# A change to a kernel

A Trainium2 kernel in Tile for eight cores. Each change is traced through the code before it is run; then its result is given, and at the end why.

## The inputs

From the reference program:

~~~python
kernel_name = 'mk_xattn_ffn_d2_seqx_r4_cdb3c2'
~~~

The reference program's inputs, by name, type and shape, before any split over the cores:

~~~text
x: bfloat16 [32, 128, 1024]
ctx_4096: bfloat16 [32, 128, 1024]
L0_ffn_W_base: bfloat16 [1024, 1024]
L0_ffn_b_base: bfloat16 [1024]
L0_ffn_W_router: bfloat16 [8, 1024]
L0_ffn_A_stack: bfloat16 [8, 16, 1024]
L0_ffn_B_stack: bfloat16 [8, 1024, 16]
L1_xattn_Wq: bfloat16 [128, 128]
L1_xattn_bq: bfloat16 [128]
L1_xattn_Wk: bfloat16 [128, 128]
L1_xattn_bk: bfloat16 [128]
L1_xattn_Wv: bfloat16 [128, 128]
L1_xattn_bv: bfloat16 [128]
L1_xattn_Wo: bfloat16 [128, 128]
L1_xattn_bo: bfloat16 [128]
L1_ffn_A: bfloat16 [4, 16, 1024]
L1_ffn_B: bfloat16 [4, 1024, 16]
L1_ffn_Wr: bfloat16 [4, 1024]
~~~

## The kernel

This version passes the check below.

~~~python
import numpy as np
import ml_dtypes
import concourse.bass as bass
import concourse.tile as tile
from concourse import mybir
from concourse.libnrt import PhysicalAddress, get_dma_mask_from_physical, logical_to_physical_core_id
F32 = mybir.dt.float32
BF = mybir.dt.bfloat16
ALU = mybir.AluOpType
ACT = mybir.ActivationFunctionType
AX = mybir.AxisListType
NB = 4
NBC = 2
NEG = -1.0e30
OFFSET = [0.0, 20.0, 40.0, 60.0]
def input_shard_spec():
    s = ("core_a", "core_b", "hbm")
    return {"x": (s, None, None), "ctx_4096": (s, None, None)}
def _dft_tables():
    l = np.arange(128)
    f, fi, h = np.arange(65), np.arange(1, 64), np.arange(64) + 0.5
    def c(ff):
        return np.cos(2 * np.pi * np.outer(ff, l) / 128)
    def s(ff):
        return -np.sin(2 * np.pi * np.outer(ff, l) / 128)
    def clamp(m):
        m = m.copy()
        m[:, 127] -= m.sum(1)
        return m
    w = np.full((65, 1), 2.0)
    w[0] = w[64] = 1.0
    re = np.vstack([w * c(f), 2 * c(fi)]) / 128
    im = np.vstack([2 * s(f), -2 * s(fi)]) / 128
    ro = np.vstack([c(h), c(h)]) / 128
    io = np.vstack([s(h), -s(h)]) / 128
    mb = np.vstack([c(f), s(fi)]).T
    mb[127, 0] += 128
    rc = re.copy()
    rc[0] = 0
    return [
        np.vstack([c(f), s(fi)]).T, mb, np.vstack([s(f), c(fi)]).T,
        clamp(np.vstack([c(h), s(h)])).T, clamp(np.vstack([s(h), c(h)])).T,
        np.vstack([c(h), s(h)]).T, rc, -im, 0.5 * re, 0.5 * im, ro, io, np.eye(128),
    ]
def _tables():
    dft = np.concatenate(_dft_tables(), axis=1)
    p = np.arange(128)
    h, t = p // 16, p % 16
    sel = np.zeros((128, 16, 128))
    for i in range(16):
        sel[:, i, :] = (t[:, None] == i) & (h[:, None] == p[None, :] // 16)
    key = np.arange(32)
    mask = np.where((key[None] >= t[:, None]) & (key[None] <= t[:, None] + 15), 0.0, NEG)
    hm = ((h % 4)[:, None] == np.arange(4)[None]).astype(float)
    og = (p[:, None] // 32 == np.arange(4)[None]).astype(float)
    rest = np.concatenate([sel.reshape(128, -1), mask, hm, og], axis=1)
    return dft.astype(ml_dtypes.bfloat16), rest.astype(ml_dtypes.bfloat16)
def kernel(tc, ins, outs):
    nc = tc.nc
    out = outs[0]
    V, S, G, T = nc.vector, nc.scalar, nc.gpsimd, nc.tensor
    dft_np, rest_np = _tables()
    dft_d = nc.inline_tensor(dft_np, name="dft_tab")
    rest_d = nc.inline_tensor(rest_np, name="rest_tab")
    zero_d = nc.inline_tensor(np.zeros((128, 4096), ml_dtypes.bfloat16), name="zero_tab")
    from contextlib import ExitStack
    es = ExitStack()
    with es:
        cst = es.enter_context(tc.tile_pool(name="cst", bufs=1))
        psA_pool = es.enter_context(tc.tile_pool(name="psA", bufs=6, space=bass.MemoryType.PSUM))
        psB_pool = es.enter_context(tc.tile_pool(name="psB", bufs=2, space=bass.MemoryType.PSUM))
        sm = es.enter_context(tc.tile_pool(name="sm", bufs=3))
        def psA():
            return psA_pool.tile([128, 512], F32, name="psA", tag="psA")
        def psB():
            return psB_pool.tile([128, 512], F32, name="psB", tag="psB")
        def psBb():
            return psB_pool.tile([128, 1024], BF, name="psBb", tag="psB")
        xs, cs = [], []
        dft = cst.tile([128, 13 * 128], BF, name="dft")
        rest = cst.tile([128, 2088], BF, name="rest")
        for b in range(NB):
            xb = cst.tile([128, 1024], BF, name=f"x{b}")
            cb = cst.tile([128, 1040], BF, name=f"c{b}")
            xs.append(xb)
            cs.append(cb)
        nc.sync.dma_start(out=xs[0][:], in_=ins["x"][0])
        nc.sync.dma_start(out=dft[:], in_=dft_d[:])
        nc.sync.dma_start(out=cs[0][:, 8:1032], in_=ins["ctx_4096"][0])
        nc.sync.dma_start(out=xs[1][:], in_=ins["x"][1])
        nc.sync.dma_start(out=cs[1][:, 8:1032], in_=ins["ctx_4096"][1])
        for b in range(NB):
            G.memset(cs[b][:, 0:8], 0.0)
            G.memset(cs[b][:, 1032:1040], 0.0)
        MA, MB, MD, MBo, MDo, MEo, MG1, MG2, MGe1, MGe2, MGo1, MGo2, ID = [
            dft[:, i * 128:(i + 1) * 128] for i in range(13)]
        NS = 3
        kps = [cst.tile([128, 1040], BF, name=f"kp{i}") for i in range(NB)]
        ptbd = [cst.tile([128, 8, 4, 128], BF, name=f"ptbd{i}") for i in range(NS)]
        vz = [cst.tile([128, 8, 8, 32], BF, name=f"vz{i}") for i in range(NS)]
        slots = [0]
        for i in range(NB):
            G.memset(kps[i][:, 0:8], 0.0)
            G.memset(kps[i][:, 1032:1040], 0.0)
        sums = {}
        recv = [nc.dram_tensor(f"recv_buf{b}", [8, 128, 1024], BF) for b in range(NB)]
        bqko = cst.tile([128, 4], BF, name="bqko")
        brow = cst.tile([128, 1024], BF, name="brow")
        bvraw = cst.tile([1, 128], BF, name="bvraw")
        mhalf = cst.tile([128, 1], F32, name="mhalf")
        V.memset(mhalf[:], -0.5)
        A0T = cst.tile([128, 8, 136], BF, name="A0T")
        WbT = cst.tile([128, 8, 1024], BF, name="WbT")
        B0T = cst.tile([128, 1024], BF, name="B0T")
        A1T = cst.tile([128, 8, 68], BF, name="A1T")
        B1T = cst.tile([64, 1024], BF, name="B1T")
        wT = cst.tile([128, 4, 128], BF, name="wT")
        bia = cst.tile([128, 3], F32, name="bia")
        vedge = cst.tile([1, 2, 4, 32], BF, name="vedge")
        hmf = cst.tile([128, 4], F32, name="hmf")
        wk = es.enter_context(tc.tile_pool(name="wk", bufs=2))
        A0raw = wk.tile([128, 1024], BF, name="A0raw", tag="wt")
        A1raw = wk.tile([68, 1024], BF, name="A1raw", tag="wt")
        W0raw = wk.tile([8, 1024], BF, name="W0raw", tag="P", bufs=3)
        B0raw = wk.tile([128, 8, 8, 16], BF, name="B0raw", tag="cw", bufs=2)
        B1raw = wk.tile([128, 8, 4, 16], BF, name="B1raw", tag="rex", bufs=2)
        wqkvo = wk.tile([128, 4, 128], BF, name="wqkvo", tag="o")
        Wbraw = [ptbd[NS - 2 + i][:].rearrange("p a b c -> p (a b c)").rearrange("p (n d) -> p n d", n=4) for i in range(2)]
        nc.sync.dma_start(out=A0raw[:], in_=ins["L0_ffn_A_stack"].rearrange("e r d -> (e r) d"))
        nc.sync.dma_start(out=W0raw[:], in_=ins["L0_ffn_W_router"][:, :])
        for i in range(2):
            nc.sync.dma_start(out=Wbraw[i], in_=ins["L0_ffn_W_base"][i * 512:(i + 1) * 512, :].rearrange("(n p) d -> p n d", p=128))
        bb = ins["L0_ffn_b_base"].rearrange("(a d) -> a d", a=1)
        nc.sync.dma_start(out=brow[:], in_=bass.AP(bb.tensor, bb.offset, [[0, 128], [1, 1024]]))
        for e in range(8):
            nc.sync.dma_start(out=B0raw[:, :, e, :], in_=ins["L0_ffn_B_stack"][e].rearrange("(n p) r -> p n r", p=128))
        nc.sync.dma_start(out=xs[2][:], in_=ins["x"][2])
        nc.sync.dma_start(out=cs[2][:, 8:1032], in_=ins["ctx_4096"][2])
        nc.sync.dma_start(out=rest[:], in_=rest_d[:])
        for i, n in enumerate(["q", "k", "v", "o"]):
            nc.sync.dma_start(out=wqkvo[:, i, :], in_=ins["L1_xattn_W" + n][:, :])
        for i, n in enumerate(["q", "k", "o", "v"]):
            nc.sync.dma_start(out=bqko[:, i:i + 1], in_=ins["L1_xattn_b" + n].rearrange("(d a) -> d a", a=1))
        nc.sync.dma_start(out=bvraw[:], in_=ins["L1_xattn_bv"].rearrange("(a d) -> a d", a=1))
        nc.sync.dma_start(out=A1raw[0:64, :], in_=ins["L1_ffn_A"].rearrange("e r d -> (e r) d"))
        nc.sync.dma_start(out=A1raw[64:68, :], in_=ins["L1_ffn_Wr"][:, :])
        for e in range(4):
            nc.sync.dma_start(out=B1raw[:, :, e, :], in_=ins["L1_ffn_B"][e].rearrange("(n p) r -> p n r", p=128))
        nc.sync.dma_start(out=xs[3][:], in_=ins["x"][3])
        nc.sync.dma_start(out=cs[3][:, 8:1032], in_=ins["ctx_4096"][3])
        def windows(t, hf):
            a = t[:, hf * 512:hf * 512 + 512]
            return bass.AP(a.tensor, a.offset, [list(a.ap[0]), [16, 32], [1, 32]])
        V.memset(vedge[:], 0.0)
        V.memset(vedge[:, 0, 0, 0:8], -1.0)
        V.memset(vedge[:, 1, 3, 24:32], -1.0)
        sel = rest[:, 0:2048].rearrange("p (t c) -> p t c", t=16)
        mask = rest[:, 2048:2080]
        og = rest[:, 2084:2088]
        def tr(ps, src, m):
            T.transpose(ps, src, ID[:m, :m])
        def weights():
            yield 1.0
            pst = psBb()
            for n in range(8):
                tr(pst[:, n * 128:(n + 1) * 128], A0raw[:, n * 128:(n + 1) * 128], 128)
            S.copy(A0T[:, :, 0:128], pst[:].rearrange("p (n c) -> p n c", n=8))
            yield 1.0
            pst = psBb()
            for n in range(8):
                tr(pst[:, n * 8:(n + 1) * 8], W0raw[:, n * 128:(n + 1) * 128], 8)
            S.copy(A0T[:, :, 128:136], pst[:, 0:64].rearrange("p (n c) -> p n c", n=8))
            for d in range(8):
                yield 1.0
                pst = psBb()
                for n in range(8):
                    tr(pst[:, n * 128:(n + 1) * 128], Wbraw[n // 4][:, n % 4, d * 128:(d + 1) * 128], 128)
                S.copy(WbT[:, d, :], pst[:])
            yield 1.0
            pst = psBb()
            for n in range(8):
                tr(pst[:, n * 128:(n + 1) * 128], B0raw[:, n, :, :].rearrange("p e r -> p (e r)"), 128)
            S.copy(B0T[:], pst[:])
            for i in range(NS):
                nc.sync.dma_start(out=vz[i][:].rearrange("p a b c -> p (a b c)"), in_=zero_d[:, 0:2048])
                nc.sync.dma_start(out=ptbd[i][:].rearrange("p a b c -> p (a b c)"), in_=zero_d[:, 0:4096])
            yield 1.0
            pst = psBb()
            for n in range(4):
                tr(pst[:, n * 128:(n + 1) * 128], wqkvo[:, n, :], 128)
            S.copy(wT[:], pst[:, 0:512].rearrange("p (n c) -> p n c", n=4))
            S.mul(bia[:, 0:1], bqko[:, 0:1], 0.25)
            S.copy(bia[:, 1:2], bqko[:, 1:2])
            V.tensor_copy(hmf[:], rest[:, 2080:2084])
            pso = psB()
            T.matmul(pso[:, 0:1], wT[:, 3, :], bqko[:, 3:4], start=True, stop=False)
            T.matmul(pso[:, 0:1], ID, bqko[:, 2:3], start=False, stop=True)
            V.tensor_copy(bia[:, 2:3], pso[:, 0:1])
            yield 1.0
            cm = sm.tile([128, 1], F32, name="cm")
            V.tensor_reduce(cm[0:68, :], A1raw[:], AX.X, ALU.add)
            V.tensor_scalar(cm[0:68, :], cm[0:68, :], 1.0 / 1024, None, ALU.mult)
            V.tensor_scalar(A1raw[:], A1raw[:], cm[0:68, 0:1], None, ALU.subtract)
            pst = psBb()
            for n in range(8):
                tr(pst[:, n * 68:(n + 1) * 68], A1raw[:, n * 128:(n + 1) * 128], 68)
            S.copy(A1T[:], pst[:, 0:544].rearrange("p (n c) -> p n c", n=8))
            yield 1.0
            pst = psBb()
            for n in range(8):
                tr(pst[0:64, n * 128:(n + 1) * 128], B1raw[:, n, :, :].rearrange("p e r -> p (e r)"), 128)
            S.copy(B1T[:], pst[0:64, :])
        def cols(j):
            return slice(j * 512, (j + 1) * 512)
        def mm(ps, lhsT, rhs, j, start, stop):
            T.matmul(ps[:], lhsT, rhs[:, cols(j)], start=start, stop=stop)
        def layernorm(src, dst):
            st = sm.tile([128, 2, 6], F32, name="st")
            mv = sm.tile([128, 2], F32, name="mv")
            rs = sm.tile([128, 1], F32, name="rs")
            for j in range(2):
                V.bn_stats(out=st[:, j, :], in_=src[:, j * 512:(j + 1) * 512])
            V.bn_aggr(out=mv[:], in_=st[:])
            G.tensor_scalar(rs[:], mv[:, 1:2], 1e-5, None, ALU.add)
            G.tensor_tensor(rs[:], rs[:], mhalf[:], ALU.pow)
            V.tensor_scalar(dst, src, mv[:, 0:1], rs[:, 0:1], ALU.subtract, ALU.mult)
        def pool_stats(src, sx):
            sq = wk.tile([128, 1024], BF, name="sq", tag="xn")
            s2 = sm.tile([128, 1], F32, name="s2")
            mv = sm.tile([128, 1], F32, name="mv1")
            t = sm.tile([128, 1], F32, name="t1")
            rs = sm.tile([128, 1], F32, name="rs")
            S.activation(sq[:], src, ACT.Square, accum_out=s2[:])
            G.tensor_scalar(mv[:], sx[:, 0:1], sx[:, 1:2], 1.0 / 1024, ALU.add, ALU.mult)
            G.tensor_scalar(t[:], mv[:], mv[:, 0:1], 1e-5, ALU.mult, ALU.subtract)
            G.tensor_scalar(t[:], s2[:], 1.0 / 1024, t[:, 0:1], ALU.mult, ALU.subtract)
            G.tensor_tensor(rs[:], t[:], mhalf[:], ALU.pow)
            return mv, rs
        def l0_attn(b):
            x, c = xs[b], cs[b][:, 8:1032]
            xn = wk.tile([128, 1024], BF, name="xn")
            layernorm(x[:], xn[:])
            yield 3.5
            sp = []
            for i, m in enumerate((MB, MD, MBo, MDo)):
                t = wk.tile([128, 1024], BF, name=f"sp{i}")
                for j in range(2):
                    p = psA()
                    mm(p, m, c, j, True, True)
                    S.copy(t[:, cols(j)], p[:])
                sp.append(t)
                yield 1.1
            Bt, Dt, Bo, Do = sp
            wt = wk.tile([128, 1024], BF, name="wt")
            st = []
            for j in range(2):
                pr = []
                p = psA()
                mm(p, MA, xn, j, True, True)
                for i, t in enumerate((Bt, Dt)):
                    q = wk.tile([128, 512], BF, name=f"pr{i}")
                    V.tensor_tensor(q[:], p[:], t[:, cols(j)], ALU.mult)
                    pr.append(q)
                cor = psA()
                for k in range(4):
                    sl = slice(k * 128, (k + 1) * 128)
                    T.matmul(cor[:, sl], pr[0][:, sl], MG1, start=True, stop=False)
                    T.matmul(cor[:, sl], pr[1][:, sl], MG2, start=False, stop=True)
                co = wk.tile([128, 4, 128], F32, name="corS")
                S.copy(co[:], cor[:].rearrange("p (k t) -> p k t", k=4))
                top = sm.tile([128, 4, 8], F32, name="top")
                for k in range(4):
                    V.max(out=top[:, k, :], in_=co[:, k, :])
                st.append((co, top))
                yield 2.6
            ws = []
            for j in range(2):
                co, top = st[j]
                cr = wk.tile([128, 4, 128], F32, name="cr")
                sh = wk.tile([128, 4, 128], F32, name="sh")
                e = wk.tile([128, 4, 128], BF, name="e")
                w = wk.tile([128, 4, 128], BF, name="w")
                v9 = sm.tile([128, 4], F32, name="v9")
                ssum = sm.tile([128, 4], F32, name="ssum")
                rsum = sm.tile([128, 4], F32, name="rsum")
                G.tensor_tensor(sh[:], co[:], top[:, :, 0:1].broadcast_to([128, 4, 128]), ALU.subtract)
                S.activation(e[:], sh[:], ACT.Exp)
                for k in range(4):
                    V.match_replace(out=cr[:, k, :], in_to_replace=top[:, k, :], in_values=co[:, k, :], imm_value=-3.0e38)
                V.tensor_reduce(v9[:], cr[:], AX.X, ALU.max)
                for k in range(4):
                    V.scalar_tensor_tensor(w[:, k, :], co[:, k, :], v9[:, k:k + 1], e[:, k, :], ALU.is_ge, ALU.mult, accum_out=ssum[:, k:k + 1])
                V.reciprocal(rsum[:], ssum[:])
                G.tensor_tensor(w[:], w[:], rsum[:].unsqueeze(2).broadcast_to([128, 4, 128]), ALU.mult)
                ws.append(w)
                yield 3.0
            for j in range(2):
                pt = psBb()
                for k in range(4):
                    tr(pt[:, k * 128:(k + 1) * 128], ws[j][:, k, :], 128)
                S.copy(wt[:, cols(j)], pt[:, 0:512])
                yield 1.0
            for j in range(2):
                prs = []
                for m, ts in ((MA, (Bt, Dt)), (MEo, (Bo, Do))):
                    p = psA()
                    mm(p, m, wt, j, True, True)
                    for t in ts:
                        q = wk.tile([128, 512], BF, name=f"pw{len(prs)}")
                        V.tensor_tensor(q[:], p[:], t[:, cols(j)], ALU.mult)
                        prs.append(q)
                    yield 1.2
                p = psA()
                for i, m in enumerate((MGe1, MGe2, MGo1, MGo2)):
                    T.matmul(p[:], m, prs[i][:], start=(i == 0), stop=False)
                mm(p, ID, x, j, False, True)
                S.copy(x[:, cols(j)], p[:])
                yield 2.0
        def transpose_x(xn):
            pt = psBb()
            for k in range(8):
                tr(pt[:, k * 128:(k + 1) * 128], xn[:, k * 128:(k + 1) * 128], 128)
            xT = wk.tile([128, 8, 128], BF, name="xT")
            S.copy(xT[:], pt[:].rearrange("p (n c) -> p n c", n=8))
            return xT
        def moe_gate(hl, E, scale, rs=None):
            nh = E * 16
            hs = sm.tile([128, nh + 8], F32, name=f"hs{E}")
            if E < 8:
                G.memset(hs[:, nh + E:nh + 8], NEG)
            S.copy(hs[:, 0:nh + E], hl[:, 0:nh + E])
            lg = hs[:, nh:nh + 8]
            t8 = sm.tile([128, 8], F32, name="t8")
            V.max(out=t8[:], in_=lg)
            nm = sm.tile([128, 1], F32, name="nm")
            ex = sm.tile([128, 8], F32, name="ex")
            if rs is None:
                V.tensor_scalar(nm[:], t8[:, 0:1], -1.0, None, ALU.mult)
                S.activation(ex[:], lg, ACT.Exp, bias=nm[:, 0:1])
            else:
                V.tensor_scalar(nm[:], t8[:, 0:1], rs[:, 0:1], -1.0, ALU.mult, ALU.mult)
                S.activation(ex[:], lg, ACT.Exp, bias=nm[:, 0:1], scale=rs[:, 0:1])
            g = sm.tile([128, 8], F32, name="g")
            gs = sm.tile([128, 1], F32, name="gs")
            V.scalar_tensor_tensor(g[:], lg, t8[:, 1:2], ex[:], ALU.is_ge, ALU.mult, accum_out=gs[:])
            gr = sm.tile([128, 1], F32, name="gr")
            V.reciprocal(gr[:], gs[:])
            if rs is not None:
                V.tensor_scalar(gr[:], gr[:], rs[:, 0:1], None, ALU.mult)
            V.tensor_scalar(g[:], g[:], gr[:, 0:1], scale, ALU.mult, ALU.mult)
            h = sm.tile([128, E, 16], BF, name=f"h{E}")
            V.tensor_tensor(h[:], hs[:, 0:nh].rearrange("p (e r) -> p e r", e=E), g[:, 0:E].unsqueeze(2).broadcast_to([128, E, 16]), ALU.mult)
            pt = psBb()
            tr(pt[0:nh, 0:128], h[:].rearrange("p e r -> p (e r)"), 128)
            hT = sm.tile([nh, 128], BF, name=f"hT{E}")
            V.tensor_copy(hT[:], pt[0:nh, 0:128])
            return hT
        def l0_ffn(b, x1):
            xn = wk.tile([128, 1024], BF, name="xn")
            layernorm(x1[:], xn[:])
            G.tensor_tensor(x1[:], x1[:], brow[:], ALU.add)
            yield 3.5
            xT = transpose_x(xn)
            yield 1.8
            hl = psB()
            for k in range(8):
                T.matmul(hl[:, 0:136], xT[:, k, :], A0T[:, k, :], start=(k == 0), stop=(k == 7))
            hT = moe_gate(hl, 8, 2.0)
            yield 4.5
            sx = sm.tile([128, 2], F32, name="sx", bufs=8)
            for j in range(2):
                p = psA()
                for k in range(8):
                    T.matmul(p[:], xT[:, k, :], WbT[:, k, cols(j)], start=(k == 0), stop=False)
                mm(p, ID, x1, j, False, False)
                mm(p, hT[:], B0T, j, False, True)
                S.activation(x1[:, cols(j)], p[:], ACT.Identity, accum_out=sx[:, j:j + 1])
            sums[b] = sx
            yield 5.5
        def l1_attn(b, x2):
            cpad = cs[b]
            kp = kps[b]
            for j in range(2):
                p = psA()
                mm(p, wT[:, 1, :], cpad[:, 8:1032], j, True, True)
                S.activation(kp[:, 8 + j * 512:520 + j * 512], p[:], ACT.Identity, bias=bia[:, 1:2])
            yield 1.5
            xn = wk.tile([128, 1024], BF, name="xn")
            mv, rs = pool_stats(x2[:], sums[b][:])
            V.tensor_scalar(xn[:], x2[:], mv[:, 0:1], rs[:, 0:1], ALU.subtract, ALU.mult)
            yield 3.5
            qbs = []
            for j in range(2):
                p = psA()
                mm(p, wT[:, 0, :], xn, j, True, True)
                q = wk.tile([128, 512], BF, name="q")
                S.activation(q[:], p[:], ACT.Identity, bias=bia[:, 0:1], scale=0.25)
                qb = wk.tile([128, 32, 4, 16], BF, name="qb", bufs=4)
                for h in range(4):
                    V.tensor_scalar(qb[:, :, h, :], q[:].rearrange("p (n t) -> p n t", t=16), hmf[:, h:h + 1], None, ALU.mult)
                qbs.append(qb)
                yield 1.8
            sx = sm.tile([128, 2], F32, name="sx", bufs=8)
            sums[b] = sx
            Es = []
            for hf in range(2):
                E = wk.tile([128, 32, 32], BF, name="E", bufs=4)
                for j in range(2):
                    p = psA()
                    for n in range(16):
                        bl = j * 16 + n
                        for hh in range(2):
                            r = slice(64 * hh, 64 * hh + 64)
                            T.matmul(p[r, n * 32:n * 32 + 32], qbs[hf][r, bl, :, :].rearrange("p h t -> p (h t)"), kp[r, (hf * 32 + bl) * 16:(hf * 32 + bl) * 16 + 32], start=(n == 0), stop=False, skip_group_check=True)
                    T.matmul(p[:], ID, mask.unsqueeze(1).broadcast_to([128, 16, 32]), start=False, stop=False, skip_group_check=True)
                    nm = sm.tile([128, 16], BF, name="nmx")
                    V.tensor_reduce(nm[:], p[:].rearrange("p (n k) -> p n k", k=32), AX.X, ALU.max, negate=True)
                    T.matmul(p[:], ID, nm[:].unsqueeze(2).broadcast_to([128, 16, 32]), start=False, stop=True, skip_group_check=True)
                    S.activation(E[:, j * 16:j * 16 + 16, :], p[:].rearrange("p (n k) -> p n k", k=32), ACT.Exp)
                    yield 2.0
                Es.append(E)
            for hf in range(2):
                vzb, ptb = vz[slots[0] % NS], ptbd[slots[0] % NS]
                slots[0] += 1
                cw = wk.tile([128, 32, 32], BF, name="cw", tag="cw", bufs=2)
                G.tensor_copy(cw[:], windows(cpad, hf))
                for g in range(2):
                    pv = psA()
                    for i in range(4):
                        tl = g * 4 + i
                        o = pv[:, i * 128:(i + 1) * 128]
                        lh = cw[:, tl * 4:tl * 4 + 4, :].rearrange("p n k -> p (n k)")
                        edge = hf * 8 + tl in (0, 15)
                        T.matmul(o, lh, wT[:, 2, :], start=True, stop=not edge)
                        if edge:
                            T.matmul(o, vedge[:, hf].rearrange("p n k -> p (n k)"), bvraw[:], start=False, stop=True)
                    z = vzb[:, g * 4:g * 4 + 4]
                    z = bass.AP(z.tensor, z.offset, [list(z.ap[0]), [64, 16], [48, 2], [1, 16]])
                    S.copy(z, pv[:].rearrange("p (a two d) -> p a two d", two=2, d=16))
                    yield 1.0
                pt = psBb()
                for i in range(8):
                    tr(pt[:, i * 128:(i + 1) * 128], Es[hf][:, i * 4:i * 4 + 4, :].rearrange("p n k -> p (n k)"), 128)
                P = wk.tile([128, 8, 128], BF, name="P", bufs=3)
                V.tensor_copy(P[:], pt[:].rearrange("p (i c) -> p i c", i=8))
                rsb = sm.tile([128, 32], BF, name="rsb")
                pss = psB()
                for tl in range(8):
                    T.matmul(pss[:, tl * 4:tl * 4 + 4], P[:, tl, :], og, start=True, stop=True)
                with nc.allow_low_precision("softmax denominators are applied through a bf16 matmul"):
                    V.reciprocal(rsb[:], pss[:, 0:32])
                for g in range(4):
                    r = slice(32 * g, 32 * g + 32)
                    (V if g < 3 else G).tensor_copy(ptb[r, :, g, :], P[r, :, :])
                pe = psA()
                for t in range(16):
                    T.matmul(pe[:, t * 32:(t + 1) * 32], sel[:, t, :], rsb[:], start=True, stop=True)
                rex = wk.tile([128, 32, 16], BF, name="rex", bufs=2)
                S.copy(rex[:], pe[:].rearrange("p (t n) -> p n t", t=16))
                yield 2.5
                pa = psA()
                for tl in range(8):
                    for h in range(8):
                        T.matmul(pa[32 * (h // 2):32 * (h // 2) + 32, tl * 64:(tl + 1) * 64], vzb[:, tl, h, :], ptb[:, tl, :, h * 16:(h + 1) * 16],
                                 start=(h % 2 == 0), stop=(h % 2 == 1), skip_group_check=True)
                at = wk.tile([128, 512], BF, name="at")
                V.tensor_tensor(at[:], pa[:], rex[:].rearrange("p n t -> p (n t)"), ALU.mult)
                p = psA()
                T.matmul(p[:], wT[:, 3, :], at[:], start=True, stop=b >= 2)
                if b >= 2:
                    V.scalar_tensor_tensor(x2[:, cols(hf)], p[:], bia[:, 2:3], x2[:, cols(hf)], ALU.add, ALU.add, accum_out=sx[:, hf:hf + 1])
                else:
                    mm(p, ID, x2, hf, False, True)
                    S.activation(x2[:, cols(hf)], p[:], ACT.Identity, bias=bia[:, 2:3], accum_out=sx[:, hf:hf + 1])
                yield 4.0
        def l1_ffn(b, x3, os):
            mv, rs = pool_stats(x3[:], sums[b][:])
            xT = transpose_x(x3)
            yield 2.0
            hl = psB()
            for k in range(8):
                T.matmul(hl[:, 0:68], xT[:, k, :], A1T[:, k, :], start=(k == 0), stop=(k == 7))
            hT = moe_gate(hl, 4, 4.0, rs)
            yield 4.5
            o = wk.tile([128, 1024], BF, name="o")
            for j in range(2):
                p = psA()
                mm(p, hT[:], B1T, j, True, b >= 2 or j == 1)
                if b >= 2 or j == 1:
                    V.tensor_tensor(o[:, cols(j)], p[:], x3[:, cols(j)], ALU.add)
                else:
                    mm(p, ID, x3, j, False, True)
                    S.copy(o[:, cols(j)], p[:])
            os[b] = o
            yield 2.0
        def route(arm, rank):
            src = arm.logical - arm.logical % 8 + rank
            me = logical_to_physical_core_id(src, arm.node_id_4, trn_type="TRN2")
            to = logical_to_physical_core_id(src - rank, arm.node_id_4, trn_type="TRN2")
            return PhysicalAddress.from_phys(to), get_dma_mask_from_physical(me, to)
        outv = out.rearrange("(r b) l d -> b r l d", b=NB)
        with tc.collective(replica_groups=[list(range(8))], shared_outs=[r[:] for r in recv], sems=6) as cc:
            os = {}
            finished = [False] * NB
            def batch(b):
                yield from l0_attn(b)
                yield from l0_ffn(b, xs[b])
                yield from l1_attn(b, xs[b])
                finished[b] = True
                yield from l1_ffn(b, xs[b], os)
                if b < NBC:
                    inc = cc.remote_dma_broadcast_einops(recv[b][:], os[b][:], remote_sem=cc.sems[b], repeat="R p f -> S R p f")
                    cc.wait_inc(cc.sems[b], inc, acquire=[recv[b][:]])
            live = [[OFFSET[b], b, batch(b)] for b in range(NB)]
            live.append([9.0, NB, weights()])
            while live:
                cur = min(live, key=lambda v: (v[0], v[1]))
                step = next(cur[2], None)
                if step is None:
                    live.remove(cur)
                else:
                    cur[0] += step
            pieces = [(2, 0, 64), (2, 64, 128), (3, 0, 64), (3, 64, 128)]
            for arm in tc.SwitchCoreId([mybir.EngineType.Pool, mybir.EngineType.SP], n=256):
                rank = arm.logical % 8
                if rank == 0:
                    total = sum(bin(route(arm, r)[1]).count("1") for r in range(1, 8))
                    for b in range(NBC):
                        nc.sync.dma_start(out=outv[b], in_=recv[b][:])
                    for k, (b, lo, hi) in enumerate(pieces):
                        if lo == 0:
                            nc.sync.dma_start(out=out[b], in_=os[b][:])
                        cc.wait_inc(cc.sems[NBC + k], total, acquire=[recv[b][:, lo:hi, :]])
                        nc.sync.dma_start(out=outv[b, 1:8, lo:hi, :], in_=recv[b][1:8, lo:hi, :])
                else:
                    dst, msk = route(arm, rank)
                    for k, (b, lo, hi) in enumerate(pieces):
                        cc.remote_dma(recv[b][rank, lo:hi, :], os[b][lo:hi, :], remote_sem=cc.sems[NBC + k], pid=dst.pnc, routing_id=dst.rid, dma_engine_mask=msk)
~~~

## The check

Each version is built for the chip and then run in the instruction-level simulator with its race detector on. The run must end, and the outputs must be finite and agree with the reference within bounds. A version can fail by a data race, a semaphore race, a deadlock, NaN or inf, wrong values, a read of memory that it has not written, or a refusal by the build. The simulator fills memory that was never written with NaN and refuses most reads of bytes that still belong to an earlier tile. Tile gives a tile its slot at its first write; tiles of one tag take their slots in the order in which the code first writes them, while other ready work may be reordered; a deadlock over slots is found when the kernel is built.

## Change 1, to the kernel above

~~~diff
--- before.py
+++ after.py
@@ -12,7 +12,7 @@
 NB = 4
 NBC = 2
 NEG = -1.0e30
-OFFSET = [0.0, 20.0, 40.0, 60.0]
+OFFSET = [0.0, 10.0, 32.0, 48.0]
 def input_shard_spec():
     s = ("core_a", "core_b", "hbm")
     return {"x": (s, None, None), "ctx_4096": (s, None, None)}
~~~

### Trace

1. The diff has one hunk. `OFFSET` goes from 0/20/40/60 to 0/10/32/48. It sets the start values in `live`, so it changes only the order in which `min(live, ...)` emits the steps of the four batches and `weights()`. Shapes, pools, semaphores and indices keep their text. Tags whose first-write order can move are those of `wk` (mostly two slots), `sm`, `psA` (6) and `psB` (2).

2. Step times relative to a batch start, from the yields. `l0_attn`: layernorm 0; spectra 3.5 to 6.8; correlations 7.9 and 10.5; weights of the top keys 13.1 and 16.1; `wt` 19.1 and 20.1; end 29.9. `l0_ffn`: layernorm 29.9, `transpose_x` 33.4, gate 35.2, base matmuls 39.7. `l1_attn`: `kp` 45.2, `pool_stats` and `xn` 46.7, q 50.2 and 52.0, scores 53.8 to 59.8, halves from 61.8 and 70.3. `l1_ffn`: 78.8, gate 80.8, `o` 85.3.

3. Do the weights still exist before use? `weights()` starts at 9: A0T 10, router 11, WbT 12 to 19, B0T 20, wT 21, A1T 22, B1T 23. The first reader of A0T is batch 0 at 35.2; wT is first read by a batch at 45.2. All writes precede their readers.

4. Does tag `wt` jam on `A0raw` and `A1raw`? Batch 0 writes `wt` at 19.1, after A0raw's transposes at 10. Batch 1 writes it at 10+19.1=29.1, after A1raw's at 22. Batch 2 at 51.1 follows batch 0's last read at 25.5. There is room each time.

5. Tags `corS` and `sp0`..`sp3`: batch 1 writes `corS` at 17.9 and 20.5, after batch 0's reads at 13.1 and 16.1. Batch 2 writes `sp0` at 35.5, after batch 0's last read before 27.9; batch 3 at 51.5 comes after batch 1's at about 37. These hold.

6. Tag `xn` also carries `sq` (`name="sq", tag="xn"`), with two slots. Early trips: batch 0 at 0, batch 1 at 10, batch 0 ffn at 29.9, batch 2 at 32, batch 1 ffn at 39.9. Each finds an earlier tile read out. At 46.7 batch 0 needs `sq` then `xn`, with earlier reads finished by 43.4. At 56.7 batch 1 needs both while batch 3's `xn` lives until 58.5; `sq` has no reader, so its slot returns at once and serves `xn`.

7. Late trips of tag `xn`. Batch 3's ffn layernorm is at 48+29.9=77.9; its `xn` is read only by `transpose_x` at 81.4. Batch 2's `pool_stats` is at 32+46.7=78.7: `sq` takes the other slot, frees it, and batch 2's `xn` takes it, with reads at 82.2 and 84.0. Batch 0's `l1_ffn` at 78.8 calls `pool_stats`, whose `sq` is the next first write of the tag. Both slots are held by tiles whose last readers stand later in the code.

8. Is that only a delay, since ready work may be reordered? Follow what hangs on batch 0's `sq`. `S.activation(sq[:], src, ACT.Square, accum_out=s2[:])` gives s2, then `rs`. At 80.8 `moe_gate(hl, 4, 4.0, rs)` uses `rs` in `nm`, `ex` and `gr`; these give `g` and `h`, and `tr(pt[0:nh, 0:128], h...)` is the first write of a `psB` tile.

9. Release through batch 3: its `xn` is read by `transpose_x` at 81.4, which first-writes another `psB` tile. 80.8 is before 81.4, so that tile comes after batch 0's gate `pt` in the tag's order. Gate `pt` waits for `sq`, `sq` waits for batch 3's `xn`, and that waits for a `psB` tile behind gate `pt`. This is a cycle.

10. Release through batch 2: its `xn` is last read at 84.0 into a `psA` tile. Batch 1 at 10+72.3=82.3 takes `psB` for `pt` and `pss`, both after gate `pt`; its `pe` in `psA` needs `rsb`, made from `pss`. `pe` precedes the 84.0 tile in the `psA` order, so this exit is closed too.

11. Does the old spacing hold a like jam? At 69.9 batch 2's ffn `xn` finds batch 1's (until 72.0) and batch 3's (until 70.5) live. Batch 3's last read is a `psA` matmul at 70.5, and the new `xn` feeds no PSUM tile until 73.4, so nothing ordered before 70.5 needs it. That wait resolves; the one in step 7 does not.

12. Weighing: the reorder leaves data dependences tracked, and no unwritten read was found. The slot cycle between `xn` and `psB` around 78.8 to 81.4 follows from first-write order whatever else is reordered, and is met when the kernel is built. The forecast is a deadlock.

Verdict before the run: it deadlocks (chance of passing: 6 in 100).

### Result

The version deadlocked.

~~~text
concourse.bass_interp.DeadlockException: Deadlock detected!
Tile hs4_3379 (needed by I-3380, InstMemset from kernel.py::330) is waiting for a slot of tag 'hs4' (without tag= or offset=, a tile's tag is its name) of pool 'sm' (bufs=3); all of that tag's slots are held by hs4_2124, hs4_2509, hs4_3120.
Tile cw_3030 (needed by I-3031, InstTensorCopy from kernel.py::426) is waiting for a slot of tag 'cw' (without tag= or offset=, a tile's tag is its name) of pool 'wk' (bufs=2); all of that tag's slots are held by cw_2575, cw_2785.
Tile sq_2086 (needed by I-2091, InstActivation from kernel.py::233) is waiting for a slot of tag 'xn' of pool 'wk' (bufs=2); all of that tag's slots are held by xn_2063, xn_2074.
If the tiles on a line above must be live at the same time, raise bufs= for their tag or give some of them another tag.
Core 0, ins I-2094, InstTensorScalarPtr from kernel.py::236 deadlocked waiting for instruction I-2091, InstActivation from kernel.py::233 to complete in instruction I-2094
Core 0, ins I-2095, InstTensorTensor from kernel.py::237 deadlocked waiting for instruction I-2094, InstTensorScalarPtr from kernel.py::236 to complete in instruction I-2095
Core 0, ins I-2131, InstTensorScalarPtr from kernel.py::341 deadlocked waiting for instruction I-2095, InstTensorTensor from kernel.py::237 to complete in instruction I-2131
Core 0, ins I-2132, InstActivation from kernel.py::342 deadlocked waiting for instruction I-2095, InstTensorTensor from kernel.py::237 to complete in instruction I-2132
Core 0, ins I-2132, InstActivation from kernel.py::342 deadlocked waiting for instruction I-2131, InstTensorScalarPtr from kernel.py::341 to complete in instruction I-2132
Core 0, ins I-2135, InstTensorScalarPtr from kernel.py::345 deadlocked waiting for instruction I-2132, InstActivation from kernel.py::342 to complete in instruction I-2135
[cut]
~~~

## Trying a fix

Steps 7 to 10 found this fault. The message's `sq_2086`, needed by I-2091, waits for tag `xn` while `xn_2063` and `xn_2074` hold both slots. A repair can take `sq` out of that queue; tag `sh` has equally large tiles, each read out in its own step.

~~~diff
--- before.py
+++ after.py
@@ -226,5 +226,5 @@
             V.tensor_scalar(dst, src, mv[:, 0:1], rs[:, 0:1], ALU.subtract, ALU.mult)
         def pool_stats(src, sx):
-            sq = wk.tile([128, 1024], BF, name="sq", tag="xn")
+            sq = wk.tile([128, 1024], BF, name="sq", tag="sh")
             s2 = sm.tile([128, 1], F32, name="s2")
             mv = sm.tile([128, 1], F32, name="mv1")
~~~

Without `sq`, tag `xn` never has a third live tile: at 78.7 batch 2 joins batch 3's tile of 77.9, and the next comes at 94.7. A `sh` tile and `sq` both take 2048 bytes per partition, so space stays equal. The lifetimes of `E`, `cw`, `rex`, `qb` and `xT` also fit, so the waits on `cw` and `hs4` look like consequences. A miscounted lifetime elsewhere is the remaining risk. Chance of passing: 91 in 100.

The patched version passed the check.

The run confirms that moving `sq` alone suffices: `hs4` and `cw` kept their slots, so their waits were consequences. It does not confirm each lifetime counted in the forecast, and the patched version was not run on a chip. The patch cures the fault and keeps the new offsets. It gives up some freedom: `sq` and the shifted scores of `l0_attn` can now wait for each other in tag `sh`.

## Why change 1 failed

The rule comes from the check's text: a tile takes its slot at its first write, and tiles of one tag are first written in code order. A scratch output that nothing reads still needs its turn. At 20/40/60 the preceding `xn` tiles had their last reads at 72.0 and 73.4, before batch 0's `sq` at 78.8, so its wait hung on nothing later.

On a chip. The build stops while the instructions are being ordered, so no program exists and nothing reaches a chip.

The trace in hindsight. Steps 7 to 10 decided it. The message confirms the holders and the chain to the gate; the return legs through `psB` and `psA` stay unshown and follow from the code. Step 4 is false in "batch 0's last read at 25.5": the `MEo` matmul also reads `wt`, at 26.7, which changes nothing, since batch 2 writes it at 51.1. Step 6 is false in "Each finds an earlier tile read out": batch 0 has no predecessor, and batch 1 at 10 comes before batch 0's last read at 10.5; it takes the second, unused slot, so there is still no jam. Step 11 compared the old spacing only at 69.9; the matching `sq` at 78.8 was left out. The trace did not mention the `hs4` and `cw` waits; the patched version passed with both tags unchanged.

To carry over. When the order in which interleaved work is emitted changes, list every tile sharing a tag in emission order with its last read, scratch outputs included. Where all slots are held, check whether the holders' readers need a tile of any tag, in PSUM or SBUF, that is ordered behind the waiting tile or its dependents.
